# Reordering of the FFN stages on the vector and tensor engines: row logits before transposed logits, and the low parts of the combine weights and slots taken late in the trip

A Trainium2 kernel in raw Bass, reviewed for correctness before it was run.

## The reference

~~~python
import numpy as np
import jax
import jax.numpy as jnp
def _softmax(x, axis=-1):
    return jax.nn.softmax(x, axis=axis)
def _gelu(x):
    return jax.nn.gelu(x, approximate=True)
def _silu(x):
    return jax.nn.silu(x)
def _sigmoid(x):
    return jax.nn.sigmoid(x)
def _layernorm(x, axis=-1, eps=1e-05):
    m = jnp.mean(x, axis=axis, keepdims=True)
    v = jnp.var(x, axis=axis, keepdims=True)
    return (x - m) / jnp.sqrt(v + eps)
def _scatter_add(tgt, idx, src, axis=0):
    return tgt.at[idx].add(src)
def _segment_sum(src, seg, n):
    return jax.ops.segment_sum(src, seg, n)
kernel_name = 'mk_macaron_d1_jaxref_r8_8325b7'
def setup_inputs(seed: int=0):
    np.random.seed(seed)
    _w = jnp.asarray
    def _L0_attn_setup():
        import jax, jax.numpy as jnp
        import numpy as np
        B_SZ, L_SEQ, D_MODEL, D_STATE = (4, 256, 128, 16)
        def _ssm_scan(u, A_log, B_param, C_param, log_dt):
            L = u.shape[1]
            dt = jnp.clip(jnp.exp(log_dt), 0.0001, 1.0)
            A_bar = jnp.exp(-jnp.exp(A_log) * dt[:, None])
            A_bar = jnp.clip(A_bar, 1e-08, 1.0 - 1e-08)
            log_A = jnp.log(A_bar)
            t_idx = jnp.arange(L, dtype=jnp.float32)
            A_powers = jnp.exp(t_idx[:, None, None] * log_A[None, :, :])
            cb_dt = C_param * B_param * dt[:, None]
            kernel = jnp.einsum('ldn,dn->ld', A_powers, cb_dt)
            n_fft = 2 * L
            Kf = jnp.fft.rfft(kernel, n=n_fft, axis=0)
            Uf = jnp.fft.rfft(u, n=n_fft, axis=1)
            y = jnp.fft.irfft(Uf * Kf[None], n=n_fft, axis=1)[:, :L]
            return y.astype(u.dtype)
        key = jax.random.key(seed)
        ks = jax.random.split(key, 6)
        x = jax.random.normal(ks[0], (B_SZ, L_SEQ, D_MODEL), jnp.float32)
        A_log = jnp.clip(jnp.log(jnp.arange(1, D_STATE + 1, dtype=jnp.float32)), -7.0, None)
        A_log = jnp.broadcast_to(A_log[None, :], (D_MODEL, D_STATE)).astype(jnp.float32)
        B_param = 0.02 * jax.random.normal(ks[1], (D_MODEL, D_STATE), jnp.float32)
        C_param = 0.02 * jax.random.normal(ks[2], (D_MODEL, D_STATE), jnp.float32)
        log_dt = 0.01 * jax.random.normal(ks[3], (D_MODEL,), jnp.float32) - 4.0
        in_w = jax.random.normal(ks[4], (2 * D_MODEL, D_MODEL), jnp.float32) / np.sqrt(D_MODEL).astype(np.float32)
        in_b = jnp.zeros((2 * D_MODEL,), jnp.float32)
        out_w = jax.random.normal(ks[5], (D_MODEL, D_MODEL), jnp.float32) / np.sqrt(D_MODEL).astype(np.float32)
        out_b = jnp.zeros((D_MODEL,), jnp.float32)
        ln_g = jnp.ones((D_MODEL,), jnp.float32)
        ln_b = jnp.zeros((D_MODEL,), jnp.float32)
        return {'x': x, 'A_log': A_log, 'B_param': B_param, 'C_param': C_param, 'log_dt': log_dt, 'in_w': in_w, 'in_b': in_b, 'out_w': out_w, 'out_b': out_b, 'ln_g': ln_g, 'ln_b': ln_b}
    _L0_attn_in = _L0_attn_setup()
    def _L0_ffn_setup():
        import jax, jax.numpy as jnp
        import numpy as np
        EPS = 1e-12
        def rms_norm(t, gamma):
            n = jnp.maximum(jnp.linalg.norm(t, axis=-1, keepdims=True), EPS)
            scale = jnp.sqrt(jnp.asarray(t.shape[-1], t.dtype))
            return t / n * scale * gamma
        key = jax.random.key(seed)
        ks = jax.random.split(key, 4)
        b, s, d = (4, 512, 128)
        e, t = (8, 64)
        hidden = 4 * d
        return {'x': jax.random.normal(ks[0], (b, s, d), dtype=jnp.float32), 'gamma_x': jnp.ones((d,), dtype=jnp.float32), 'gamma_slot': jnp.ones((d,), dtype=jnp.float32), 'slot_embeds': jax.random.normal(ks[1], (e, t, d), dtype=jnp.float32), 'w1': jax.random.normal(ks[2], (d, hidden), dtype=jnp.float32) * (1.0 / np.sqrt(d)), 'w2': jax.random.normal(ks[3], (hidden, d), dtype=jnp.float32) * (1.0 / np.sqrt(hidden))}
    _L0_ffn_in = _L0_ffn_setup()
    _d = {'L0_attn_x': _L0_attn_in['x'], 'L0_attn_A_log': _L0_attn_in['A_log'], 'L0_attn_B_param': _L0_attn_in['B_param'], 'L0_attn_C_param': _L0_attn_in['C_param'], 'L0_attn_log_dt': _L0_attn_in['log_dt'], 'L0_attn_in_w': _L0_attn_in['in_w'], 'L0_attn_in_b': _L0_attn_in['in_b'], 'L0_attn_out_w': _L0_attn_in['out_w'], 'L0_attn_out_b': _L0_attn_in['out_b'], 'L0_attn_ln_g': _L0_attn_in['ln_g'], 'L0_attn_ln_b': _L0_attn_in['ln_b'], 'L0_ffn_gamma_x': _L0_ffn_in['gamma_x'], 'L0_ffn_gamma_slot': _L0_ffn_in['gamma_slot'], 'L0_ffn_slot_embeds': _L0_ffn_in['slot_embeds'], 'L0_ffn_w1': _L0_ffn_in['w1'], 'L0_ffn_w2': _L0_ffn_in['w2']}
    _x0 = _d['L0_attn_x']
    _d['L0_attn_x'] = jax.random.normal(jax.random.fold_in(jax.random.key(seed), 1), (32, 256, 128), dtype=_x0.dtype)
    del _x0
    return _d
def reference(L0_attn_x, L0_attn_A_log, L0_attn_B_param, L0_attn_C_param, L0_attn_log_dt, L0_attn_in_w, L0_attn_in_b, L0_attn_out_w, L0_attn_out_b, L0_attn_ln_g, L0_attn_ln_b, L0_ffn_gamma_x, L0_ffn_gamma_slot, L0_ffn_slot_embeds, L0_ffn_w1, L0_ffn_w2):
    def _L0_attn_ref(x, A_log, B_param, C_param, log_dt, in_w, in_b, out_w, out_b, ln_g, ln_b):
        import jax, jax.numpy as jnp
        import numpy as np
        B_SZ, L_SEQ, D_MODEL, D_STATE = (4, 256, 128, 16)
        def _ssm_scan(u, A_log, B_param, C_param, log_dt):
            L = u.shape[1]
            dt = jnp.clip(jnp.exp(log_dt), 0.0001, 1.0)
            A_bar = jnp.exp(-jnp.exp(A_log) * dt[:, None])
            A_bar = jnp.clip(A_bar, 1e-08, 1.0 - 1e-08)
            log_A = jnp.log(A_bar)
            t_idx = jnp.arange(L, dtype=jnp.float32)
            A_powers = jnp.exp(t_idx[:, None, None] * log_A[None, :, :])
            cb_dt = C_param * B_param * dt[:, None]
            kernel = jnp.einsum('ldn,dn->ld', A_powers, cb_dt)
            n_fft = 2 * L
            Kf = jnp.fft.rfft(kernel, n=n_fft, axis=0)
            Uf = jnp.fft.rfft(u, n=n_fft, axis=1)
            y = jnp.fft.irfft(Uf * Kf[None], n=n_fft, axis=1)[:, :L]
            return y.astype(u.dtype)
        x = x.astype(jnp.float32)
        residual = x
        mu = jnp.mean(x, axis=-1, keepdims=True)
        var = jnp.mean(jnp.square(x - mu), axis=-1, keepdims=True)
        xn = (x - mu) * jax.lax.rsqrt(var + 1e-05) * ln_g + ln_b
        xz = xn @ in_w.T + in_b
        x_proj, z = (xz[..., :D_MODEL], xz[..., D_MODEL:])
        z = jax.nn.silu(z)
        y = _ssm_scan(x_proj, A_log, B_param, C_param, log_dt)
        y = y * z
        y = y @ out_w.T + out_b
        return jnp.clip(y + residual, -10.0, 10.0)
    def _L0_ffn_ref(x, gamma_x, gamma_slot, slot_embeds, w1, w2):
        import jax, jax.numpy as jnp
        import numpy as np
        EPS = 1e-12
        def rms_norm(t, gamma):
            n = jnp.maximum(jnp.linalg.norm(t, axis=-1, keepdims=True), EPS)
            scale = jnp.sqrt(jnp.asarray(t.shape[-1], t.dtype))
            return t / n * scale * gamma
        b, s, d = x.shape
        e, t, _ = slot_embeds.shape
        xn = rms_norm(x, gamma_x)
        se = rms_norm(slot_embeds, gamma_slot)
        logits = jnp.einsum('bsd,etd->bset', xn, se)
        dispatch = jax.nn.softmax(logits, axis=1)
        slots = jnp.einsum('bsd,bset->betd', xn, dispatch)
        h = jax.nn.gelu(slots @ w1, approximate=False)
        processed = h @ w2
        combine = jax.nn.softmax(logits.reshape(b, s, e * t), axis=-1)
        out = jnp.einsum('bnd,bsn->bsd', processed.reshape(b, e * t, d), combine)
        return out
    x = L0_attn_x
    x = x + 0.5 * _L0_ffn_ref(_layernorm(x, axis=-1), L0_ffn_gamma_x, L0_ffn_gamma_slot, L0_ffn_slot_embeds, L0_ffn_w1, L0_ffn_w2)
    x = x + _L0_attn_ref(_layernorm(x, axis=-1), L0_attn_A_log, L0_attn_B_param, L0_attn_C_param, L0_attn_log_dt, L0_attn_in_w, L0_attn_in_b, L0_attn_out_w, L0_attn_out_b, L0_attn_ln_g, L0_attn_ln_b)
    x = x + 0.5 * _L0_ffn_ref(_layernorm(x, axis=-1), L0_ffn_gamma_x, L0_ffn_gamma_slot, L0_ffn_slot_embeds, L0_ffn_w1, L0_ffn_w2)
    return x
_drawn_inputs = setup_inputs
def setup_inputs(seed=0):
    import zlib
    import numpy as np
    out = dict(_drawn_inputs(seed))
    spreads = {'L0_attn_in_b': (0.0, 2.0),
     'L0_attn_out_b': (0.0, 0.1),
     'L0_attn_ln_g': (1.0, 0.6),
     'L0_attn_ln_b': (0.0, 0.8),
     'L0_ffn_gamma_x': (1.0, 0.2),
     'L0_ffn_gamma_slot': (1.0, 0.2)}
    factors = {'L0_attn_A_log': 8.0,
     'L0_attn_B_param': 8.0,
     'L0_attn_C_param': 8.0,
     'L0_attn_log_dt': 8.0,
     'L0_attn_in_w': 8.0,
     'L0_attn_out_w': 8.0}
    for name, (base, spread) in spreads.items():
        noise = np.random.default_rng([zlib.crc32(name.encode()), seed]).standard_normal(out[name].shape)
        drawn = base * np.exp(spread * noise) if base else spread * noise
        out[name] = jnp.asarray(drawn.astype(out[name].dtype))
    for name, factor in factors.items():
        out[name] = (out[name] * factor).astype(out[name].dtype)
    return out
~~~

## The kernel before

This version passed the check below.

Parts that the change does not touch are left out, as marked.

~~~python
import math
from contextlib import ExitStack
import concourse.bass as bass
from concourse import mybir
F32 = mybir.dt.float32
F32R = mybir.dt.float32r
F16 = mybir.dt.float16
BF16 = mybir.dt.bfloat16
ALU = mybir.AluOpType
ACT = mybir.ActivationFunctionType
AX = mybir.AxisListType.X
P = 128
LN_EPS = 1e-5
RMS_EPS = 1e-12
LOG_A_MIN = math.log(1e-8)
DT_MIN, DT_MAX = 1e-4, 1.0
CLIP = 10.0
HALF = 4096.0
WIDE = 32768.0
def macaron_kernel(nc, x_in, A_log, B_param, C_param, log_dt, in_w, in_b, out_w, out_b,
                   ln_g, ln_b, gamma_x, gamma_slot, slot_embeds, w1, w2, out):
    NB, SEQ, D = x_in.shape
    TT = SEQ // P
    NT = NB * TT
    NS = A_log.shape[1]
    SLOTS = slot_embeds.shape[0] * slot_embeds.shape[1]
    ST = SLOTS // P
    HID = w1.shape[1]
    HT = HID // P
    assert D == P and TT == 2 and ST == 4 and HT == 4 and NB % 2 == 0
    CH = 8
    NCH = D // CH
    RING = 6
    LAG0 = SEQ // 2 - 1
    KP = 384
    XCH = 8
    XB = NB // XCH
    x_dram = x_in.rearrange("b (h p) d -> p (b h) d", p=P)
    out_dram = out.rearrange("b (h p) d -> p (b h) d", p=P)
    resp_dram = nc.dram_tensor("resp_dram", [D, 2, KP], F16, kind="Internal")
    ctx = ExitStack()
    with ctx:
        def sb(name, shape, dt=F32, where=ctx):
            return where.enter_context(nc.sbuf_tensor(name, shape, dt))
        def psum(name, shape):
            return ctx.enter_context(nc.psum_tensor(name, shape, F32))
        def sem(name):
            return ctx.enter_context(nc.semaphore(name))
# ... lines 49 to 54 left out
        w2s = sb("w2s", [P, HT, D])
        seh = sb("seh", [P, SLOTS], F32R)
        sel = sb("sel", [P, SLOTS], F32R)
        inT = sb("inT", [P, 2 * D])
        binh = sb("binh", [P, 2 * D], F32R)
# ... lines 60 to 83 left out
        xn = sb("xn", [P, 2, TT, D + 1], F32)
        xTh = sb("xTh", [P, 2, SEQ], F32R)
        xTl = sb("xTl", [P, 2, SEQ], F32R)
        E_c = sb("E_c", [P, TT, SLOTS], F32)
        E_d = sb("E_d", [P, TT, SLOTS], F32)
        E_cTh = sb("E_cTh", [P, 2, ST, SEQ], F16)
        E_cTl = sb("E_cTl", [P, 2, ST, SEQ], F16)
        slots_n = sb("slots_n", [P, ST, D], F32)
        sTh = sb("sTh", [P, SLOTS], F32R)
        sTl = sb("sTl", [P, SLOTS], F32R)
        hT = sb("hT", [P, HT, SLOTS], F32)
        proch = sb("proch", [P, ST, D], F16)
# ... lines 96 to 98 left out
        ncolmax = sb("ncolmax", [P, ST], BF16)
        rowmax = sb("rowmax", [P, TT], F32)
        nrowmax = sb("nrowmax", [P, TT], F32)
        rowsum = sb("rowsum", [P, 2, TT], F32)
# ... lines 103 to 160 left out
        res, resb, yg, updc = xc, xm, mT[:, SEQ:].rearrange("p (h d) -> p h d", h=TT), sig
        bankL = psum("bankL", [P, TT, SLOTS])
        bankT = psum("bankT", [P, 2, 512])
        bankH = psum("bankH", [P, 2, 512])
        bankM = psum("bankM", [P, 2, 512])
        LT = bankT[:, :, :].rearrange("p a (s t) -> p (a s) t", t=SEQ)
        SC = 130
# ... lines 168 to 175 left out
        wsum_s, bound_ps, b2_s, rb_s, w2_s = (sem(n) for n in ("wsum_s", "bound_ps", "b2_s", "rb_s", "w2_s"))
        bias_s, ones_s, rstd_s, EcTh_s, proch_s = (sem(n) for n in ("bias_s", "ones_s", "rstd_s", "EcTh_s", "proch_s"))
        n2_s, nrm_s, in_row, inT_ps, mix_set = (sem(n) for n in ("n2_s", "nrm_s", "in_row", "inT_ps", "mix_set"))
        ssm_exp, logA_s, powers_s, cbs_s = (sem(n) for n in ("ssm_exp", "logA_s", "powers_s", "cbs_s"))
# ... lines 180 to 184 left out
        xn_s, xT_ps, xTh_s, xT_s = (sem(n) for n in ("xn_s", "xT_ps", "xTh_s", "xT_s"))
        LT_ps, L_ps, Ld_ps = (sem(n) for n in ("LT_ps", "L_ps", "Ld_ps"))
        cmax_s, ncmax_s, rmax_s, nrmax_s = (sem(n) for n in ("cmax_s", "ncmax_s", "rmax_s", "nrmax_s"))
        Ec_s, Ed_s, EcT_ps, EcT_s = (sem(n) for n in ("Ec_s", "Ed_s", "EcT_ps", "EcT_s"))
        rrow_s, hrrow_s = sem("rrow_s"), sem("hrrow_s")
        slots_ps, rslot_s, slots_s = (sem(n) for n in ("slots_ps", "rslot_s", "slots_s"))
        sT_ps, sTh_s, sT_s = (sem(n) for n in ("sT_ps", "sTh_s", "sT_s"))
        h_ps, gelu_s, proc_ps, proc_s = (sem(n) for n in ("h_ps", "gelu_s", "proc_ps", "proc_s"))
        out_ps, x_s = sem("out_ps"), sem("x_s")
# ... lines 194 to 209 left out
        def h_bank(k):
            return (bankH[:, 0, :], bankH[:, 1, :], bankM[:, 0, :], bankH[:, 0, :])[k]
        def i_is(i, n):
            return type(i) is int and i == n
# ... lines 214 to 217 left out
        CONV_ROUNDS = NCH // RING
        def split3(eng, out_ap, ah, al, bh, bl, stop=True, start=True):
            eng.matmul(out_ap, ah, bh, start=start, stop=False)
            eng.matmul(out_ap, ah, bl, start=False, stop=False)
# ... lines 222 to 230 left out
        def conv_bank(s):
            b = (bankH, bankM, bankL)[s // 2]
            return b[:, s % 2, :].rearrange("p (c n) -> p c n", n=2 * NB)
        def conv_rounds(eng, chunk):
# ... lines 235 to 278 left out
        def _(pool):
# ... lines 280 to 305 left out
            def gains():
# ... lines 307 to 311 left out
                while n:
                    link(pool.tensor_tensor(cbn[:, 0:n], cbn[:, 0:n], cbn[:, n:2 * n], ALU.add))
                    n //= 2
                link(pool.tensor_scalar(cbs[:, :], cbn[:, 0:1], 1e-18, 1.01 / HALF, ALU.max, ALU.mult))
                link(pool.tensor_tensor(rcbs[:, :], cbs[:, :], mone[:, :], ALU.pow))
                pool.tensor_scalar(cb[:, :], cb[:, :], rcbs[:, 0:1], None, ALU.mult).then_inc(cbs_s, 1)
# ... lines 318 to 329 left out
            def response_parts():
# ... lines 331 to 334 left out
                pool.tensor_tensor(respp[:, 1, LAG0:LAG0 + SEQ], resp[:, :], respp[:, 0, LAG0:LAG0 + SEQ],
                                   ALU.subtract).then_inc(resp_s, 1)
            def centred(dst, b, done, value):
                t = b * TT
# ... lines 339 to 405 left out
        def _(act):
# ... lines 407 to 426 left out
            def second_half(base, i):
                act.wait_ge(sT_ps, i + (base + 1))
                act.activation(sTh[:, :], bankM[:, 0, :], ACT.Copy).then_inc(sTh_s, 1)
                for k in range(HT):
                    act.wait_ge(h_ps, i * HT + (base * HT + k + 1))
                    act.activation(hT[:, k, :], h_bank(k), ACT.Gelu).then_inc(gelu_s, 1)
            def combine_weights(base, i, nxt):
                act.wait_ge(nrmax_s, i + (base + 2))
                for t in range(TT):
                    act.activation(E_c[:, t, :], bankL[:, t, :], ACT.Exp, bias=nrowmax[:, t:t + 1],
                                   accum_out=rowsum[:, nxt, t:t + 1]).then_inc(Ec_s, 1)
            def parts(base, i, nxt, has):
                if has(0):
                    act.wait_ge(proc_ps, i + (base + 1))
                    act.activation(proch[:, :, :].rearrange("p s d -> p (s d)"), bankH[:, 1, :], ACT.Copy)\
                       .then_inc(proch_s, 1)
                if has(1):
                    act.wait_ge(Ld_ps, i + (base + 2))
                    act.activation(E_d[:, :, :], bankL[:, :, :], ACT.Exp).then_inc(Ed_s, 1)
                    act.wait_ge(EcT_ps, i + (base + 2))
                    act.activation(E_cTh[:, nxt, :, :], LT, ACT.Copy, scale=HALF).then_inc(EcTh_s, 1)
            def body1(i, par, has):
                if has(0):
# ... lines 450 to 456 left out
                if has(-2):
                    uz = bankM[:, 0, :].rearrange("p (h r c) -> p h r c", h=2, r=2)
                    act.wait_ge(uz_ps, i - 1)
                    act.activation(u_part(0, i - 2), uz[:, :, 0, :], ACT.Copy).then_inc(uh_s, 1)
# ... lines 461 to 478 left out
                act.activation(y_of(c * CH, CH), conv_bank(s), ACT.Copy).then_inc(y_s, 1)
            conv_rounds(act, take_y)
            steps(act, body2, **FFN2)
        @block.vector
        def _(dve):
            count = [0]
            def link(ins):
                count[0] += 1
                ins.then_inc(dve_seq, 1)
                dve.wait_ge(dve_seq, count[0])
            for h in range(2):
                e = dve.memset(xn[:, h, :, D:D + 1], 1.0)
            dve.memset(ones[:, :], 1.0).then_inc(ones_s, 1)
            link(dve.memset(brep[:, 0:P], 0.0))
            link(dve.memset(brep[0:1, 0:P], 1.0))
            link(dve.memset(brep[64:65, 0:P], 1.0))
            dve.tensor_copy(oneh[:, :], brep[:, 0:P]).then_inc(ones_s, 1)
            dve.wait_ge(w_g, 32)
            dve.wait_ge(w_se, 16)
            link(dve.tensor_tensor(gslot[:, :], gslot[:, :], gxrow[:, :], ALU.mult))
            dve.tensor_tensor(se_n[:, :, :], raw_se[:, :, :],
                              gslot[:, :].unsqueeze(1).to_broadcast([P, ST, D]), ALU.mult).then_inc(se_row, 1)
            dve.wait_ge(se_sum, 1)
            dve.tensor_scalar(ms[:, :], ss[:, :], 1.0 / D, RMS_EPS * RMS_EPS / D, ALU.mult, ALU.max).then_inc(se_floor, 1)
            def slots_scale():
                dve.wait_ge(se_row, 1)
                dve.wait_ge(se_scale, 1)
                for s in range(ST):
                    e = dve.tensor_scalar(se_n[:, s, :], se_n[:, s, :], sef[:, s:s + 1], None, ALU.mult)
                e.then_inc(se_row, 1)
            def slots_parts():
                dve.wait_ge(seT_ps, 1)
                link(dve.tensor_copy(seh[:, :], bankH[:, 0, :]))
                dve.tensor_tensor(sel[:, :], bankH[:, 0, :], seh[:, :].bitcast(F32), ALU.subtract).then_inc(se_s, 1)
            def w1_parts():
                dve.wait_ge(w_w1, 32)
                dve.wait_ge(w1h_s, 1)
                link(dve.tensor_scalar(w1g[:, :], raw_w1[:, :], gxcol[:, 0:1], None, ALU.mult))
                dve.tensor_tensor(w1l[:, :], w1g[:, :], w1h[:, :].bitcast(F32), ALU.subtract).then_inc(w1_s, 1)
            def in_rows():
                dve.wait_ge(w_io, 112)
                link(dve.tensor_tensor(inw[:, :, :], raw_in[:, :, :],
                                       brow[:, :].unsqueeze(1).to_broadcast([P, 2, D]), ALU.mult))
                link(dve.reduce_sum(bias[:, :], inw[:, :, :], AX))
                link(dve.tensor_tensor(bias[:, :], bias[:, :], inb[:, :], ALU.add))
                link(dve.tensor_tensor(inw[:, :, :], raw_in[:, :, :],
                                       grow[:, :].unsqueeze(1).to_broadcast([P, 2, D]), ALU.mult))
                link(dve.tensor_tensor(insq[:, 0, :], inw[:, 0, :], inw[:, 0, :], ALU.mult))
                link(dve.reduce_sum(n2[:, :], insq[:, 0, :], AX))
                dve.tensor_scalar(n2[:, :], n2[:, :], float(D) * 1.01, 1e-30, ALU.mult, ALU.max).then_inc(n2_s, 1)
            def in_scale():
                dve.wait_ge(n2_s, 1)
                dve.wait_ge(nrm_s, 1)
                link(dve.tensor_scalar(nbias[:, :], bias[:, 0:1], -1.0, None, ALU.mult))
                link(dve.tensor_tensor(nbias[:, :], bias[:, 0:1], nbias[:, :], ALU.max))
                link(dve.scalar_tensor_tensor(out=ubound[:, :], in0=n2[:, :], scalar=nrm[:, 0:1], in1=nbias[:, :],
                                              op0=ALU.mult, op1=ALU.add))
                link(dve.tensor_scalar(ubound[:, :], ubound[:, :], 1.0 / HALF, None, ALU.mult))
                link(dve.reciprocal(rub[:, :], ubound[:, :]))
                link(dve.tensor_scalar(inw[:, 0, :], inw[:, 0, :], rub[:, 0:1], None, ALU.mult))
                link(dve.tensor_scalar(bias[:, 0:1], bias[:, 0:1], rub[:, 0:1], None, ALU.mult))
                dve.wait_ge(cbs_s, 1)
                dve.tensor_scalar(oscale[:, :], ubound[:, :], cbs[:, 0:1], None, ALU.mult).then_inc(in_row, 1)
            def in_parts():
                dve.wait_ge(inT_ps, 1)
                link(dve.tensor_copy(brep[:, :], bankH[:, 0, 0:2 * D]))
                dve.tensor_copy(inT[:, :], bankM[:, 0, 0:2 * D])
                dve.tensor_scalar(outT[:, :], bankM[:, 0, 2 * D:3 * D], oscale[:, 0:1], None, ALU.mult)\
                   .then_inc(bias_s, 1)
            def bias_parts():
                link(dve.tensor_copy(binh[:, :], brep[:, :]))
                link(dve.tensor_tensor(brep[:, :], brep[:, :], binh[:, :].bitcast(F32), ALU.subtract))
                dve.tensor_copy(binh[64:P, :], brep[64:P, :]).then_inc(mix_set, 1)
            def proc_bound():
                dve.wait_ge(bound_ps, 1)
                link(dve.reduce_max(w2max[:, :], bankH[:, 1, 0:D], AX))
                link(dve.tensor_tensor(b2[:, :], w2max[:, :], bankH[:, 1, D:D + 1], ALU.mult))
                dve.tensor_scalar(b2[:, :], b2[:, :], D * 1.01 / (WIDE * WIDE), 1e-30, ALU.mult, ALU.max)\
                   .then_inc(b2_s, 1)
            def w2_scale():
                dve.wait_ge(rb_s, 1)
                dve.wait_ge(w_w2, 16)
                dve.tensor_scalar(w2s[:, :, :], raw_w2[:, :, :], rb[:, 0:1], None, ALU.mult).then_inc(w2_s, 1)
                link(dve.reciprocal(bscale[:, :], rb[:, :]))
                link(dve.tensor_scalar(cscale[:, :], bscale[:, :], 0.5 / HALF, None, ALU.mult))
            def silu_z(i):
                z_b = z[:, :, bass.ds(i - 3, 1), :].rearrange("p h o c -> p h (o c)")
                dve.wait_ge(e1_s, i - 2)
                dve.reciprocal(rsig[:, :, :], upd[:, :, :]).then_inc(sig_s, 1)
                dve.wait_ge(sig_s, i - 2)
                dve.wait_ge(zc_s, i - 2)
                dve.tensor_tensor(z_b, z_b, rsig[:, :, :], ALU.mult).then_inc(z_s, 1)
            def ffn_body(base, i, par, has):
                first = base == 0
                nxt = 1 - par
                if has(0):
                    dve.wait_ge(sTh_s, i + (base + 1))
                    dve.tensor_tensor(sTl[:, :], bankM[:, 0, :], sTh[:, :].bitcast(F32), ALU.subtract).then_inc(sT_s, 1)
                if has(1):
                    if first and has(-1):
                        dve.wait_ge(x_s, i)
                    if not first and has(3):
                        dve.wait_ge(mixed, i + 4)
                    dve.wait_ge(LT_ps, i + (base + 2))
                    dve.reduce_max(colmax[:, :], LT, AX).then_inc(cmax_s, 1)
                    dve.wait_ge(L_ps, i + (base + 2))
                    dve.reduce_max(rowmax[:, :], bankL[:, :, :], AX).then_inc(rmax_s, 1)
                    dve.wait_ge(rmax_s, i + (base + 2))
                    dve.tensor_scalar(nrowmax[:, :], rowmax[:, :], -1.0, None, ALU.mult).then_inc(nrmax_s, 1)
                    dve.wait_ge(cmax_s, i + (base + 2))
                    dve.tensor_scalar(ncolmax[:, :], colmax[:, :], -1.0, None, ALU.mult).then_inc(ncmax_s, 1)
                elif first and has(-1):
                    dve.wait_ge(x_s, i)
                elif not first and has(3):
                    dve.wait_ge(mixed, i + 4)
                if first and i_is(i, -2):
                    slots_scale()
                if has(2):
                    dve.wait_ge(xT_ps, i + (base + 3))
                    dve.tensor_copy(xTh[:, par, :], bankM[:, 1, 0:SEQ]).then_inc(xTh_s, 1)
                    dve.wait_ge(xTh_s, i + (base + 3))
                    dve.tensor_tensor(xTl[:, par, :], bankM[:, 1, 0:SEQ], xTh[:, par, :].bitcast(F32),
                                      ALU.subtract).then_inc(xT_s, 1)
                if first and i_is(i, -2):
                    slots_parts()
                if first and i_is(i, -1):
                    proc_bound()
                    w1_parts()
                if has(3):
                    if first and type(i) is int and (i + 3) % XB == 0:
                        dve.wait_ge(x_in_s[(i + 3) // XB], 16)
                    if first and i_is(i, 2):
                        for c in range((i + 3) // XB + 1, XCH):
                            dve.wait_ge(x_in_s[c], 16)
                    for t in range(TT):
                        e = dve.bn_stats(bn6[:, t, :], tile((i + 3) * TT + t).rearrange("p o d -> p (o d)"))
                    e.then_inc(bn_s, 1)
                again = first and has(-1)
                if again:
                    for t in range(TT):
                        e = dve.bn_stats(bnm[:, t, :], tile((i - 1) * TT + t).rearrange("p o d -> p (o d)"))
                    e.then_inc(mbn_s, 1)
                if first and i_is(i, 0):
                    in_rows()
                if first and i_is(i, 1):
                    in_scale()
                if first and i_is(i, 2):
                    bias_parts()
                draining = type(i) is int and i >= NB
                if first and has(-3):
                    dve.wait_ge(e_s, i - 2)
                    dve.tensor_scalar(upd[:, :, :], sig[:, :, :], 1.0, None, ALU.add).then_inc(e1_s, 1)
                    if not draining:
                        silu_z(i)
                if has(3):
                    dve.wait_ge(bn_s, i + (base + 4))
                if again:
                    dve.wait_ge(mbn_s, i)
                if has(0):
                    dve.wait_ge(proch_s, i + (base + 1))
                    dve.tensor_tensor(procl[:, :, :].rearrange("p s d -> p (s d)"), bankH[:, 1, :],
                                      proch[:, :, :].rearrange("p s d -> p (s d)"), ALU.subtract).then_inc(proc_s, 1)
                if has(3):
                    for t in range(TT):
                        e = dve.bn_aggr(mean_var[:, nxt, t, :], bn6[:, t, :])
                    e.then_inc(mv_s, 1)
                if again:
                    for t in range(TT):
                        e = dve.bn_aggr(new_mv[:, t, :], bnm[:, t, :])
                    e.then_inc(mag_s, 1)
                if has(1):
                    dve.wait_ge(EcTh_s, i + (base + 2))
                    dve.scalar_tensor_tensor(out=E_cTl[:, nxt, :, :], in0=LT, scalar=HALF, in1=E_cTh[:, nxt, :, :],
                                             op0=ALU.mult, op1=ALU.subtract).then_inc(EcT_s, 1)
                if has(3):
                    dve.wait_ge(mv_s, i + (base + 4))
                    dve.tensor_scalar(floor_var[:, nxt, :], mean_var[:, nxt, :, 1],
                                      LN_EPS * RMS_EPS * RMS_EPS / D, None, ALU.max).then_inc(var_s, 1)
                if again:
                    dve.wait_ge(mag_s, i)
                    dve.tensor_scalar(mix_var[:, 0, nxt, :], new_mv[:, :, 1], 1.0 + LN_EPS, LN_EPS * LN_EPS,
                                      ALU.mult, ALU.add)
                    dve.tensor_scalar(mix_var[:, 1, nxt, :], new_mv[:, :, 1], LN_EPS, None, ALU.add).then_inc(mvar_s, 1)
                    dve.tensor_scalar(nmean[:, bass.ds((i - 1) * TT, TT)], new_mv[:, :, 0], -1.0, None, ALU.mult)\
                       .then_inc(mvar_s, 1)
                if first and i_is(i, 1):
                    in_parts()
                if first and has(-2):
                    uz = bankM[:, 0, :].rearrange("p (h r c) -> p h r c", h=2, r=2)
                    dve.wait_ge(uh_s, i - 1)
                    dve.wait_ge(zc_s, i - 1)
                    dve.tensor_tensor(u_part(1, i - 2), uz[:, :, 0, :], u_part(0, i - 2), ALU.subtract).then_inc(u_s, 1)
                side = not first and has(4)
                if side:
                    dve.wait_ge(resb_s, i + 5)
                    dve.wait_ge(o_ps, i + 5)
                    dve.tensor_tensor(upd[:, :, :], bankM[:, 0, 0:SEQ].rearrange("p (h d) -> p h d", h=2),
                                      resb[:, :, :], ALU.add).then_inc(upd_s, 1)
                if first and i_is(i, -1):
                    w2_scale()
                if has(1):
                    dve.reciprocal(rrow[:, :], rowsum[:, nxt, :]).then_inc(rrow_s, 1)
                if side:
                    dve.wait_ge(upd_s, i + 5)
                    dve.tensor_scalar(updc[:, :, :], upd[:, :, :], CLIP, -CLIP, ALU.min, ALU.max).then_inc(updc_s, 1)
                if has(1):
                    dve.wait_ge(rrow_s, i + (base + 2))
                    dve.tensor_scalar(hrrow[:, nxt, :], rrow[:, :], cscale[:, 0:1], None, ALU.mult).then_inc(hrrow_s, 1)
                    dve.wait_ge(slots_ps, i + (base + 2))
                    dve.reciprocal(rslot[:, :, :], slot_ps[:, :, :, D]).then_inc(rslot_s, 1)
                if side:
                    dve.wait_ge(updc_s, i + 5)
                    dve.tensor_tensor(tile((i + 4) * TT, TT), tile((i + 4) * TT, TT), updc[:, :, :], ALU.add)\
                       .then_inc(mixed, 1)
                if has(1):
                    dve.wait_ge(rslot_s, i + (base + 2))
                    dve.tensor_tensor(slots_n[:, :, :].rearrange("p (a s) d -> p a s d", a=2), slot_ps[:, :, :, 0:D],
                                      rslot[:, :, :].unsqueeze(3).to_broadcast([P, 2, 2, D]), ALU.mult)\
                       .then_inc(slots_s, 1)
                if has(3):
                    dve.wait_ge(scale_s, i + (base + 4))
                    for t in range(TT):
                        e = dve.tensor_scalar(xn[:, nxt, t, 0:D].unsqueeze(1), tile((i + 3) * TT + t),
                                              mean_var[:, nxt, t, 0:1], scale_x[:, nxt, t:t + 1],
                                              ALU.subtract, ALU.mult)
                    e.then_inc(xn_s, 1)
                if has(0):
                    dve.wait_ge(hrrow_s, i + (base + 1))
                    dve.wait_ge(out_ps, i + (base + 1))
                    for t in range(TT):
                        n = i * TT + t
                        e = dve.scalar_tensor_tensor(out=tile(n), in0=bankM[:, 1, t * D:(t + 1) * D].unsqueeze(1),
                                                     scalar=hrrow[:, par, t:t + 1], in1=tile(n),
                                                     op0=ALU.mult, op1=ALU.add)
                    e.then_inc(x_s, 1)
                if first and has(-3) and draining:
                    silu_z(i)
            steps(dve, lambda i, par, has: ffn_body(0, i, par, has), **FFN1)
            steps(dve, lambda i, par, has: ffn_body(NB, i, par, has), **FFN2)
        @block.tensor
        def _(pe):
            def combine(par, t):
                dst = bankM[:, 1, t * D:(t + 1) * D]
                for s in range(ST):
                    eh, el = (m[:, par, s, t * P:(t + 1) * P] for m in (E_cTh, E_cTl))
                    pe.matmul(dst, eh, proch[:, s, :], start=(s == 0), stop=False)
                    pe.matmul(dst, eh, procl[:, s, :], start=False, stop=False)
                    e = pe.matmul(dst, el, proch[:, s, :], start=False, stop=(s == ST - 1))
                return e
            def set_up_slots():
                pe.wait_ge(se_row, 2)
                for s in range(ST):
                    e = pe.transpose(bankH[:, 0, s * P:(s + 1) * P], se_n[:, s, :], ident[:, :])
                e.then_inc(seT_ps, 1)
                pe.wait_ge(ones_s, 1)
                pe.wait_ge(wsum_s, 2)
                for k in range(HT):
                    pe.matmul(bankH[:, 1, 0:D], ones[:, :], w2sq[:, k, :], start=(k == 0), stop=(k == HT - 1))
                pe.matmul(bankH[:, 1, D:D + 1], ones[:, :], w1sum[:, :], start=True, stop=True).then_inc(bound_ps, 1)
            def set_up_mixer():
                pe.wait_ge(in_row, 1)
                pe.wait_ge(w_io, 112)
                for r in range(2):
                    pe.transpose(bankM[:, 0, r * D:(r + 1) * D], inw[:, r, :], ident[:, :])
                    pe.matmul(bankH[:, 0, r * D:(r + 1) * D], bias[:, r:r + 1].to_broadcast([P, P]), ident[:, :],
                              start=True, stop=True)
                pe.transpose(bankM[:, 0, 2 * D:3 * D], raw_out[:, :], ident[:, :]).then_inc(inT_ps, 1)
            def ffn_body(base, i, par, has):
                first = base == 0
                nxt = 1 - par
                side = has(-2) if first else has(4)
                n_side = i - 1 if first else i + 5
                if has(0):
                    pe.wait_ge(slots_s, i + (base + 1))
                    if first and has(-3):
                        pe.wait_ge(u_s, i - 2)
                    if not first:
                        pe.wait_ge(upd_s, min(i + 4, NB) if type(i) is int else i + 4)
                    for s in range(ST):
                        e = pe.transpose(bankM[:, 0, s * P:(s + 1) * P], slots_n[:, s, :], ident[:, :])
                    e.then_inc(sT_ps, 1)
                if has(1):
                    pe.wait_ge(xT_s, i + (base + 2))
                    if first and i_is(i, -1):
                        pe.wait_ge(se_s, 1)
                    if has(0):
                        pe.wait_ge(EcT_s, i + (base + 1))
                    for s in range(ST):
                        e = pe.matmul(LT[:, s, :], seh[:, s * P:(s + 1) * P], xTh[:, nxt, :], start=True, stop=True)
                    e.then_inc(LT_ps, 1)
                if has(1):
                    for t in range(TT):
                        e = split3(pe, bankL[:, t, :], xTh[:, nxt, t * P:(t + 1) * P], xTl[:, nxt, t * P:(t + 1) * P],
                                   seh[:, :], sel[:, :])
                    e.then_inc(L_ps, 1)
                if has(2):
                    pe.wait_ge(xn_s, i + (base + 3))
                    if has(-1):
                        pe.wait_ge(x_s, i + base)
                    if has(1):
                        pe.wait_ge(xT_s, i + (base + 2))
                    for t in range(TT):
                        e = pe.transpose(bankM[:, 1, t * P:(t + 1) * P], xn[:, par, t, 0:D], ident[:, :])
                    e.then_inc(xT_ps, 1)
                if first and i_is(i, -2):
                    set_up_slots()
                if has(0):
                    pe.wait_ge(sT_s, i + (base + 1))
                    if first and i_is(i, 0):
                        pe.wait_ge(w1_s, 1)
                        pe.wait_ge(w2_s, 1)
                    for k in range(HT):
                        if k == 3:
                            pe.wait_ge(gelu_s, i * HT + (base * HT + 1))
                        split3(pe, h_bank(k), w1h[:, k * P:(k + 1) * P], w1l[:, k * P:(k + 1) * P],
                               sTh[:, :], sTl[:, :]).then_inc(h_ps, 1)
                    for k in range(2):
                        pe.wait_ge(gelu_s, i * HT + (base * HT + 2 + k))
                        project(k)
                if side:
                    if has(0):
                        pe.wait_ge(gelu_s, i * HT + (base * HT + HT))
                    if first:
                        pe.wait_ge(xm_s, n_side)
                        for t in range(TT):
                            pe.transpose(bankH[:, 0, t * P:(t + 1) * P], xm[:, t, :], ident[:, :])
                            e = pe.transpose(bankH[:, 0, SEQ + t * P:SEQ + (t + 1) * P], xm[:, t, :], flip[:, :])
                        e.then_inc(mT_ps, 1)
                    else:
                        pe.wait_ge(yg_s, n_side)
                        for t in range(TT):
                            e = pe.transpose(bankH[:, 0, t * P:(t + 1) * P], yg[:, t, :], ident[:, :])
                        e.then_inc(ygT_ps, 1)
                if has(0):
                    pe.wait_ge(gelu_s, i * HT + (base * HT + HT))
                    project(2)
                    project(3).then_inc(proc_ps, 1)
                if has(1):
                    pe.wait_ge(Ec_s, i * TT + ((base + 2) * TT))
                    pe.wait_ge(ncmax_s, i + (base + 2))
                    for t in range(TT):
                        for s in range(ST):
                            e = pe.matmul(bankL[:, t, s * P:(s + 1) * P], ncolmax[:, s:s + 1].to_broadcast([P, P]),
                                          identb[:, :], start=False, stop=True, skip_group_check=True)
                    e.then_inc(Ld_ps, 1)
                    for s in range(ST):
                        for t in range(TT):
                            e = pe.transpose(LT[:, s, t * P:(t + 1) * P], E_c[:, t, s * P:(s + 1) * P], ident[:, :])
                    e.then_inc(EcT_ps, 1)
                if first and i_is(i, 1):
                    set_up_mixer()
                if side and first:
                    pe.wait_ge(mT_s, n_side)
                    if i_is(i, 2):
                        pe.wait_ge(mix_set, 1)
                        pe.wait_ge(ones_s, 2)
                    if not has(0):
                        pe.wait_ge(u_s, i - 2)
                    for t in range(TT):
                        dst = bankM[:, 0, t * 2 * D:(t + 1) * 2 * D]
                        pe.matmul(dst, oneh[:, :], binh[:, :], start=True, stop=False, skip_group_check=True)
                        pe.matmul(dst[:, 0:D], mT[:, SEQ + t * P:SEQ + (t + 1) * P], inT[:, 0:D],
                                  start=False, stop=True, skip_group_check=True)
                        e = pe.matmul(dst[:, D:2 * D], mT[:, t * P:(t + 1) * P], inT[:, D:2 * D],
                                      start=False, stop=True, skip_group_check=True)
                    e.then_inc(uz_ps, 1)
                if side and not first:
                    pe.wait_ge(ygT_s, n_side)
                    if not has(0) and has(3):
                        pe.wait_ge(upd_s, i + 4)
                    for t in range(TT):
                        e = pe.matmul(bankM[:, 0, t * D:(t + 1) * D], mT[:, t * P:(t + 1) * P], outT[:, :],
                                      start=True, stop=True)
                    e.then_inc(o_ps, 1)
                if has(1):
                    pe.wait_ge(Ed_s, i + (base + 2))
                    if has(0):
                        pe.wait_ge(proc_s, i + (base + 1))
                    if first and i_is(i, -1):
                        pe.wait_ge(b2_s, 1)
                    if first and i_is(i, 1):
                        pe.wait_ge(bias_s, 1)
                    if side:
                        pe.wait_ge(mT_s if first else ygT_s, n_side)
                    for s in range(ST):
                        for t in range(TT):
                            e = pe.matmul(slot_ps[:, s // 2, s % 2, 0:D + 1], E_d[:, t, s * P:(s + 1) * P],
                                          xn[:, nxt, t, :], start=(t == 0), stop=(t == TT - 1))
                    e.then_inc(slots_ps, 1)
                if has(0):
# ... lines 869 to 901 left out
_INS = ['L0_attn_x', 'L0_attn_A_log', 'L0_attn_B_param', 'L0_attn_C_param', 'L0_attn_log_dt', 'L0_attn_in_w',
        'L0_attn_in_b', 'L0_attn_out_w', 'L0_attn_out_b', 'L0_attn_ln_g', 'L0_attn_ln_b', 'L0_ffn_gamma_x',
        'L0_ffn_gamma_slot', 'L0_ffn_slot_embeds', 'L0_ffn_w1', 'L0_ffn_w2']
def kernel(**inputs):
# ... lines 906 to 911 left out
    for name in _INS:
        a = _np.ascontiguousarray(inputs[name])
        arrays[f"in_{name}"] = a
        args.append(nc.dram_tensor(f"in_{name}", a.shape, _mybir.dt.from_np(a.dtype), kind="ExternalInput").ap())
    args.append(nc.dram_tensor("out_x", inputs['L0_attn_x'].shape, _mybir.dt.from_np(_np.dtype("float32")),
# ... lines 917 to 920 left out
~~~

## The change

The change shortens the critical path of each FFN trip. The tensor engine produces the row logits `bankL` before the transposed logits `LT`, so the row maximum that gates the combine exponential comes first. The vector engine takes `E_cTl` after the normalised slots are handed over. It takes `sTl` one trip earlier, after the slots, so the next trip's first FFN matmul finds it ready.

~~~diff
--- before.py
+++ after.py
@@ -570,20 +570,17 @@
                 dve.tensor_tensor(z_b, z_b, rsig[:, :, :], ALU.mult).then_inc(z_s, 1)
             def ffn_body(base, i, par, has):
                 first = base == 0
                 nxt = 1 - par
-                if has(0):
-                    dve.wait_ge(sTh_s, i + (base + 1))
-                    dve.tensor_tensor(sTl[:, :], bankM[:, 0, :], sTh[:, :].bitcast(F32), ALU.subtract).then_inc(sT_s, 1)
                 if has(1):
                     if first and has(-1):
                         dve.wait_ge(x_s, i)
                     if not first and has(3):
                         dve.wait_ge(mixed, i + 4)
+                    dve.wait_ge(L_ps, i + (base + 2))
+                    dve.reduce_max(rowmax[:, :], bankL[:, :, :], AX).then_inc(rmax_s, 1)
                     dve.wait_ge(LT_ps, i + (base + 2))
                     dve.reduce_max(colmax[:, :], LT, AX).then_inc(cmax_s, 1)
-                    dve.wait_ge(L_ps, i + (base + 2))
-                    dve.reduce_max(rowmax[:, :], bankL[:, :, :], AX).then_inc(rmax_s, 1)
                     dve.wait_ge(rmax_s, i + (base + 2))
                     dve.tensor_scalar(nrowmax[:, :], rowmax[:, :], -1.0, None, ALU.mult).then_inc(nrmax_s, 1)
                     dve.wait_ge(cmax_s, i + (base + 2))
                     dve.tensor_scalar(ncolmax[:, :], colmax[:, :], -1.0, None, ALU.mult).then_inc(ncmax_s, 1)
@@ -645,12 +642,8 @@
                 if again:
                     for t in range(TT):
                         e = dve.bn_aggr(new_mv[:, t, :], bnm[:, t, :])
                     e.then_inc(mag_s, 1)
-                if has(1):
-                    dve.wait_ge(EcTh_s, i + (base + 2))
-                    dve.scalar_tensor_tensor(out=E_cTl[:, nxt, :, :], in0=LT, scalar=HALF, in1=E_cTh[:, nxt, :, :],
-                                             op0=ALU.mult, op1=ALU.subtract).then_inc(EcT_s, 1)
                 if has(3):
                     dve.wait_ge(mv_s, i + (base + 4))
                     dve.tensor_scalar(floor_var[:, nxt, :], mean_var[:, nxt, :, 1],
                                       LN_EPS * RMS_EPS * RMS_EPS / D, None, ALU.max).then_inc(var_s, 1)
@@ -694,8 +687,15 @@
                     dve.wait_ge(rslot_s, i + (base + 2))
                     dve.tensor_tensor(slots_n[:, :, :].rearrange("p (a s) d -> p a s d", a=2), slot_ps[:, :, :, 0:D],
                                       rslot[:, :, :].unsqueeze(3).to_broadcast([P, 2, 2, D]), ALU.mult)\
                        .then_inc(slots_s, 1)
+                if has(1):
+                    dve.wait_ge(EcTh_s, i + (base + 2))
+                    dve.scalar_tensor_tensor(out=E_cTl[:, nxt, :, :], in0=LT, scalar=HALF, in1=E_cTh[:, nxt, :, :],
+                                             op0=ALU.mult, op1=ALU.subtract).then_inc(EcT_s, 1)
+                if has(1):
+                    dve.wait_ge(sTh_s, i + (base + 2))
+                    dve.tensor_tensor(sTl[:, :], bankM[:, 0, :], sTh[:, :].bitcast(F32), ALU.subtract).then_inc(sT_s, 1)
                 if has(3):
                     dve.wait_ge(scale_s, i + (base + 4))
                     for t in range(TT):
                         e = dve.tensor_scalar(xn[:, nxt, t, 0:D].unsqueeze(1), tile((i + 3) * TT + t),
@@ -760,18 +760,18 @@
                 if has(1):
                     pe.wait_ge(xT_s, i + (base + 2))
                     if first and i_is(i, -1):
                         pe.wait_ge(se_s, 1)
+                    for t in range(TT):
+                        e = split3(pe, bankL[:, t, :], xTh[:, nxt, t * P:(t + 1) * P], xTl[:, nxt, t * P:(t + 1) * P],
+                                   seh[:, :], sel[:, :])
+                    e.then_inc(L_ps, 1)
+                if has(1):
                     if has(0):
                         pe.wait_ge(EcT_s, i + (base + 1))
                     for s in range(ST):
                         e = pe.matmul(LT[:, s, :], seh[:, s * P:(s + 1) * P], xTh[:, nxt, :], start=True, stop=True)
                     e.then_inc(LT_ps, 1)
-                if has(1):
-                    for t in range(TT):
-                        e = split3(pe, bankL[:, t, :], xTh[:, nxt, t * P:(t + 1) * P], xTl[:, nxt, t * P:(t + 1) * P],
-                                   seh[:, :], sel[:, :])
-                    e.then_inc(L_ps, 1)
                 if has(2):
                     pe.wait_ge(xn_s, i + (base + 3))
                     if has(-1):
                         pe.wait_ge(x_s, i + base)
~~~

## The check

The check is the build for the chip, then a run in the instruction-level simulator with its race detector on. The run must end, and the outputs must be finite and agree with the reference within bounds. The ways it can end:

A. it passes
B. a data race: two accesses to the same memory (SBUF, PSUM or DRAM) that nothing orders, a PSUM bank conflict among them
C. a semaphore race: a wait that different increments can meet, or an increment or clear that is not ordered with a wait and can change what the wait sees
D. deadlock or hang: instructions wait on each other for ever, whether the build finds the cycle, the simulator stops, or the run times out
E. NaN or inf turns up in an output or on the way
F. wrong values: finite, but they differ from the reference by more than the check allows
G. a read of memory that was never written or still holds another tile's data, or an access out of bounds
H. the build refuses the kernel: no space, an operand or instruction that the hardware rules do not allow, or a check of the builder such as low-precision accumulation
I. the chip stops the program with an error

## The review, before the run

**Vector engine waiting on the next trip (least trusted).** In trip i the vector engine now runs `dve.wait_ge(sTh_s, i + (base + 2))`.
- That count comes from ACT's `second_half` of trip i+1, behind `sT_ps`, which PE raises at the head of its trip i+1.
- PE's waits there are `slots_s >= i+base+2`, `u_s >= i-1`, and in FFN2 `upd_s >= min(i+5, NB)`. The vector engine raises all three in trip i above the new wait.
- PE must first finish trip i. Of its visible waits, `proc_s`, `Ed_s`, `xT_s`, and `mT_s` or `ygT_s` depend on vector work above the new wait. `x_s >= i+base` belongs to vector trip i-1.
- Below the new wait in trip i remain only `xn(i+3)`, the x update of tile i, and the draining `silu_z`. The last runs only when `has(1)` is false.
- PE wants `x_s >= i+1+base` in trip i+1 only under `has(2)`, after the slot transposes.
- ACT must reach `sTh` before `E_c` in a trip. The old vector order (`sTl` ahead of `nrowmax`) would already have hung otherwise.
- A cycle would need hidden code to wait for `x_s` or `xn_s` of the same trip. Nothing visible suggests that.

**Counts.**
- The old code served tile i in trips 0..NB-1 with `i+base+1`. The new code serves tile i+1 in trips -1..NB-2 with `i+base+2`.
- Each phase still has NB increments of `sT_s`. At i=-1 the waits are for 1 in FFN1 and NB+1 in FFN2.
- `EcT_s` keeps its trip and its count.

**`bankM[:, 0]`, `sTh`, `sTl`.**
- The slot transposes write the bank, ACT reads it, then the vector engine reads it after `sTh_s`.
- PE's next write there is h bank 2, behind `pe.wait_ge(sT_s, i + (base + 1))`.
- Overwriting `sTl(i)` with `sTl(i+1)` follows PE's transposes of trip i+1, and so the h matmuls of trip i.
- The Trainium skill's PSUM page says two engines in one bank and quadrant collide. Here every change of engine has a semaphore.

**`bankL` without the `EcT_s` wait in front.**
- Its readers are `rowmax`, `E_c` and `E_d`. PE already waited for `Ec_s` and `Ed_s` of the previous tile in trip i-1.
- The first L of FFN2 follows the convolution's use of `bankL`. `xT_s` leads back through `xn` and `mixed` to the mixed tile, which needs the convolution output.

**`bankT` / `LT`.**
- LT in trip i+1 still waits for `EcT_s >= i+base+2`, now raised later in vector trip i but before the `sTh_s` wait.
- None of the work `E_cTl` moved past waits on that count: `slots_ps`, `o_ps`, `upd` and `inT_ps` come from PE trip i, which needs only the previous tile's count.

**Implied orders that weaken.**
- `sT_s(i)` no longer implies that the x update of tile i-1 has read `bankM[:, 1]`.
- With `has(2)`, PE waits for `x_s` itself. At i=NB-2, `proc_s` covers it, because `procl(i)` is still issued after that update.
- At i=NB-1, combine must wait for `proc_s` in the omitted lines, since it reads `procl`.
- `E_cTl(i)` still precedes both `sTl(i)` and `procl(i)`.

**Other buffers.**
- `E_cTl[:, nxt]` was last read by combine i-1, which precedes the `EcT_ps` of trip i.
- `xn[:, nxt]` is rewritten after `slots_ps`.
- `xTh` and `xTl` are rewritten only after PE transposes that follow both L and LT.
- `nrowmax` and `ncolmax` are rewritten after `L_ps` and `LT_ps`, behind PE's use or its `Ec_s` wait.
- Both maximum chains keep their same-engine waits.

**Setup.** The `se_s` wait stays above L in trip -1. `w1_parts`, `proc_bound` and `w2_scale` in vector trip -1 all precede the new wait. `in_parts` in trip 1 does as well.

**Loops.** `steps` is called per engine and wait values grow with i, so no visible barrier or reset stops PE being one trip ahead.

**Numerics, shapes, space.** Operands, dtypes and expressions are unchanged, with no new buffer and no earlier read of unwritten memory.

Chances: A 0.88, B 0.04, C 0.01, D 0.05, E 0.003, F 0.01, G 0.003, H 0.003, I 0.001.

Forecast: A

## The result

The version failed with a data race.

~~~text
RaceCondition: Single-core race (core 0)
READ(rowsum) without proper synchronization with prior op WRITE(rowsum) which is Activation instruction #29, but this READ is only synchronized with Activation instructions through #12.
Prior Instruction I-545 : ACT Activation wait:S[nrmax_s]>=1 out=[dt.float32@E_c_set:[[1024, 128], [1, 512]], dt.float32@rowsum_set:[[4, 128], [1, 1]]] in=[dt.float32@bankL_set:[[1024, 128], [1, 512]], dt.float32@nrowmax_set:[[2, 128], [1, 1]], 1, 0] func=ActivationFunctionType.Exp  update:S[Ec_s]++1
Current Instruction I-1204 : DVE Reciprocal wait:S[dve_seq]>=10 out=[dt.float32@rrow_set:[[2, 128], [1, 2]]] in=[dt.float32@rowsum_set:[[4, 128], [1, 2]]]  update:S[rrow_s]++1
~~~

## The repair

A later version passed the same check. Against the failing version:

~~~diff
--- before.py
+++ after.py
@@ -664,18 +664,19 @@
                 side = not first and has(4)
                 if side:
                     dve.wait_ge(resb_s, i + 5)
                     dve.wait_ge(o_ps, i + 5)
                     dve.tensor_tensor(upd[:, :, :], bankM[:, 0, 0:SEQ].rearrange("p (h d) -> p h d", h=2),
                                       resb[:, :, :], ALU.add).then_inc(upd_s, 1)
                 if first and i_is(i, -1):
                     w2_scale()
                 if has(1):
+                    dve.wait_ge(Ec_s, i * TT + (base + 2) * TT)
                     dve.reciprocal(rrow[:, :], rowsum[:, nxt, :]).then_inc(rrow_s, 1)
                 if side:
                     dve.wait_ge(upd_s, i + 5)
                     dve.tensor_scalar(updc[:, :, :], upd[:, :, :], CLIP, -CLIP, ALU.min, ALU.max).then_inc(updc_s, 1)
                 if has(1):
                     dve.wait_ge(rrow_s, i + (base + 2))
                     dve.tensor_scalar(hrrow[:, nxt, :], rrow[:, :], cscale[:, 0:1], None, ALU.mult).then_inc(hrrow_s, 1)
                     dve.wait_ge(slots_ps, i + (base + 2))
                     dve.reciprocal(rslot[:, :, :], slot_ps[:, :, :, D]).then_inc(rslot_s, 1)
~~~

## Why

**The fault.** The vector engine reads ACT's row sums in `dve.reciprocal(rrow[:, :], rowsum[:, nxt, :])`. ACT writes them as a side output of the combine exponential, `accum_out=rowsum[:, nxt, t:t + 1]).then_inc(Ec_s, 1)`. The reciprocal has no wait of its own on `Ec_s`.

Before the change, the vector engine passed `dve.wait_ge(EcTh_s, i + (base + 2))` earlier in the same trip, ahead of `E_cTl`. That wait also covered the row sums. ACT raises `EcTh_s` only after `act.wait_ge(EcT_ps, i + (base + 2))`, and PE raises `EcT_ps` only after `pe.wait_ge(Ec_s, i * TT + ((base + 2) * TT))`. So `EcTh_s` implied that both exponentials of the trip had finished.

The change moved `E_cTl`, and its wait with it, below `slots_n`. The reciprocal stayed where it was, so the implied order was lost. The later `slots_ps` wait cannot replace it, because it also stands below the reciprocal.

**Which trip the message names.** ACT's instruction waits for `nrmax_s` >= 1. With `act.wait_ge(nrmax_s, i + (base + 2))` and base 0, that is i = -1; carrying this wait, it is the t = 0 exponential.

The reciprocal carries `dve_seq` >= 10. The `link` calls give this count:
- three memsets of `brep` and one `gslot` make 4;
- `slots_parts` in trip -2 makes 5;
- in trip -1, `proc_bound` makes 7, `w1_parts` 8 and `w2_scale` 10.

So the reader is the FFN1 reciprocal of trip -1, right after `w2_scale()`. In that trip the wait on `nrmax_s` orders ACT after the vector engine, but nothing visible orders the vector engine after ACT's exponential. The tool says the same: ACT is known only through #12, and the write is #29.

**Other trips.** Some trips still have an indirect order.
- In FFN1 with `has(-2)`, the `uh_s` wait leads through `uz_ps` to PE, which has passed its `Ec_s` wait in that trip.
- In FFN1 trip 1, `inT_ps` does the same.
- In FFN2 with `side`, `o_ps` does the same.

FFN1 trip 0, and FFN2 trips with `has(1)` but without `side`, have at most `proch_s`. Whether that covers the exponential depends on ACT's order in left-out lines. The evidence does not settle those trips, nor which earlier wait gave the "#12".

**The repair.** The one added line, `dve.wait_ge(Ec_s, i * TT + (base + 2) * TT)`, stands directly above the reciprocal. ACT raises `Ec_s` TT = 2 times per trip. At i = -1, base 0, the wait is for -2 + 4 = 2, so both columns of `rowsum` are written. At FFN2's first such trip it is 2·NB + 2, which follows FFN1's 2·NB increments.

It is a true data-dependency wait on the producing instruction, so it cures the fault in every trip. It closed no cycle in the passing run, and the exponential's visible wait `nrmax_s` is raised earlier in the same vector trip.

The rest of the hunk is context. The L-before-LT swap, the early `sTl` and the late `E_cTl` all remain in the passing version, so none of them fails the check once the row sums have their own wait.

## On a chip

Yes, it could do harm: the architecture overview of the Trainium skill says the engines run independently and that unsynchronised access to the same memory is a real hazard. In trip -1 the reciprocal could read `rowsum` before ACT has written it, which would give wrong combine scales in `hrrow` for the first tile. Whether the timing on a chip would let the read win is not shown by any run.

## The review in hindsight

The gap lies beside the step "None of the work `E_cTl` moved past waits on that count: `slots_ps`, `o_ps`, `upd` and `inT_ps` come from PE trip i". That step is right about who needs `EcT_s`, the semaphore the moved block raises. The review never asked what the block's own wait, `EcTh_s`, had been covering for the instructions it moved past.

The section "Implied orders that weaken" had the right question, but put it only to `sT_s` and the order of `E_cTl` against its neighbours. `rowsum` appears nowhere in the review. Its closing claim of "no earlier read of unwritten memory" was therefore not assured for `rowsum`.

The printed code showed it. The reciprocal had no wait of its own on another engine, its input is written by ACT under `Ec_s`, and the only printed waits on `Ec_s` are PE's. Walking vector trip -1 of FFN1, where `has(0)`, `has(-2)` and `side` work is absent, leaves no visible order after ACT's exponential.

## What to carry to other kernels

When a block moves later together with its wait, list every instruction it moved past and find for each input the wait that still orders it after its writer. A wait may protect reads other than the one below it, side outputs such as `accum_out` among them. Do this on the first trips of a pipelined loop, where the work that brings in indirect orders is switched off. Giving a cross-engine read its own wait on the producer's semaphore keeps that read ordered when other blocks move, as the one-line repair did here; overwrites of buffers still being read, and wait cycles, remain to be checked.
